# A change to a kernel

A Trainium2 kernel in raw Bass. Each change is traced through the code before it is run; then its result is given, and at the end why.

## The inputs

The reference program's inputs, by name, type and shape:

~~~text
L0_attn_x: float32 [4, 256, 256]
L0_attn_Wq: float32 [256, 256]
L0_attn_Wk: float32 [256, 128]
L0_attn_Wv: float32 [256, 128]
L0_attn_Wo: float32 [256, 256]
L0_attn_lam_q1: float32 [8]
L0_attn_lam_k1: float32 [8]
L0_attn_lam_q2: float32 [8]
L0_attn_lam_k2: float32 [8]
L0_attn_g: float32 [16]
L0_ffn_router_w: float32 [8, 256]
L0_ffn_gate_up_proj: float32 [8, 256, 1024]
L0_ffn_down_proj: float32 [8, 512, 256]
L0_ffn_shared_gate_w: float32 [256, 512]
L0_ffn_shared_up_w: float32 [256, 512]
L0_ffn_shared_down_w: float32 [512, 256]
~~~

## The kernel

This version passes the check below. Parts that the changes do not touch are left out, as marked.

~~~python
from contextlib import ExitStack
import math
import concourse.bass as bass
from concourse import mybir
ALU = mybir.AluOpType
ACT = mybir.ActivationFunctionType
AX_X = mybir.AxisListType.X
F32 = mybir.dt.float32
F32R = mybir.dt.float32r
BF16 = mybir.dt.bfloat16
I32 = mybir.dt.int32
U32 = mybir.dt.uint32
P = 128
BATCH, SEQ, DIM = 4, 256, 256
TILES = BATCH * SEQ // P
HALVES = SEQ // P
KC = DIM // P
EXPERTS, INNER = 8, 512
SHARED = EXPERTS
FC = INNER // P
ROUTED_MAX = TILES + EXPERTS - 1
ROUTED_SLOTS = ROUTED_MAX + 1
HEADS, KV_HEADS = 16, 8
QSUB, KSUB = 2 * HEADS, 2 * KV_HEADS
HD = DIM // HEADS // 2
VD = 2 * HD
SLOT = 32
GROUPS = QSUB // 4
SPAN = 3 * P
LN_EPS, RMS_EPS = 1e-5, 1e-6
LAMBDA_INIT = 0.8 - 0.6 * math.exp(-0.3 * 12)
ALL_GROUPS = BATCH * GROUPS
LAG_B, LAG_PV, LAG_DIF, LAG_SUM, AHEAD = 2, 3, 4, 5, 3
FIRST = 5
RING, RING_T = 8, 4
SET_OF = {("A", 0): 0, ("A", 1): 1, ("B", 0): 0, ("B", 1): 2}
ROWS_A, ROWS_B = 3 * HD, 3 * HD + 2
TURNS = TILES // 2
LESS = (0, 1, TILES, TILES + 1)
N_CONST = 16
N_SMALL, N_LATE = 2, 5 + P // VD
WARM_UP = (3, 1, 1, 1, 1, 1)
QK_LIMIT = 2.0 ** 60
N_QKV = DIM + 2 * KV_HEADS * VD
def bass_macaron(nc, x_in, wq, wk, wv, wo, lam_q1, lam_k1, lam_q2, lam_k2, g, router_t, gate_up,
# ... lines 46 to 48 left out
    with ExitStack() as ctx:
        def sb(name, shape, dt=F32):
            return ctx.enter_context(nc.sbuf_tensor(name, shape, dt))
        def sem(name):
            return ctx.enter_context(nc.semaphore(name))
        w_gu = sb("w_gu", [P, EXPERTS + 1, KC, 2 * INNER])
# ... lines 55 to 60 left out
        ident_b, mask_ts, mask_st, before = (tables[:, n, :] for n in range(4))
# ... lines 62 to 74 left out
        x_res = sb("x_res", [P, TILES, DIM])
# ... lines 76 to 81 left out
        xn_t = sb("xn_t", [P, TILES, KC, P])
# ... lines 83 to 97 left out
        tile_expert = sb("tile_expert", [P, TILES + ROUTED_SLOTS], I32)
# ... lines 99 to 101 left out
        x_t = sb("x_t", [P, KC, P])
        work = sb("work", [P, 4, INNER])
        act_g, hid = work[:, 0, :], work[:, 1, :]
        hid_t = work[:, 2, :].rearrange("p (c t) -> p c t", t=P)
# ... lines 106 to 133 left out
        ps = ctx.enter_context(nc.psum_tensor("ps", [P, 8, 512], F32))
        B_GATE, B_UP, B_HT, B_XT, B_Y, B_LOGIT, B_RANK, B_COUNT = range(8)
        B_TURN = (B_HT, B_XT)
        QKV_BANKS = (0, 1, 4, 5, 6, 7)
        B_MISC, B_O = 6, 7
        slots = nc.dram_tensor("slots", (ROUTED_SLOTS * P, DIM), F32).ap()
# ... lines 140 to 142 left out
        s_small = sem("small_loaded")
# ... lines 144 to 147 left out
        s_tables = sem("tables_ready")
# ... lines 149 to 159 left out
        s_turned = sem("turned_tiles_copied")
# ... lines 161 to 198 left out
                 "tile_t_ready", "gate_up_done", "silu_done", "hidden_ready", "hidden_turned",
                 "hidden_t_ready", "y_done", "y_ready", "y_stored")
        ffn = [{n: sem(f"{n}_{k}") for n in names} for k in range(2)]
        class Chain:
            def __init__(self, eng, s, base=0, passed=None):
                self.eng, self.s, self.base, self.passed, self.n = eng, s, base, passed, 0
            def step(self, ins):
                self.n += 1
                ins.then_inc(self.s, 1)
                self.eng.wait_ge(self.s, self.base + self.n)
                if self.passed is not None:
                    self.eng.sem_inc(self.passed, 1)
        def one(t, j):
            return t[:, bass.ds(j, 1), :].rearrange("p a d -> p (a d)")
        def rows_of(t, b, g, cols):
            return t[:, bass.ds((b + g // GROUPS) * HALVES, HALVES), cols]
        def attention_steps(eng, step, before_loop=None, after_scores=None):
            for u in range(FIRST):
                step(0, u)
            if before_loop is not None:
                before_loop()
            with eng.Fori(0, BATCH - 1) as b:
                for u in range(FIRST, FIRST + GROUPS):
                    step(b, u)
            for u in range(FIRST + (BATCH - 1) * GROUPS, ALL_GROUPS + LAG_SUM):
                step(0, u)
                if u == ALL_GROUPS + LAG_B - 1 and after_scores is not None:
                    after_scores()
        def qkv_bank(j):
            return QKV_BANKS[j % len(QKV_BANKS)]
        def tile_count(eng, less=0):
            at = LESS.index(less)
            return eng.value_load(n_tiles[0:1, at:at + 1], min_val=2 * TILES - less,
                                  max_val=TILES + ROUTED_MAX - less)
        @block.sync
        def _(sp):
            sp.dma_start(ident[:], ident_in).then_inc(s_ident, 16)
            for f in range(TURNS):
                sp.dma_start(x_res[:, 2 * f:2 * f + 2, :], x_rows[2 * f * P:2 * (f + 1) * P, :]
                             .rearrange("(j p) d -> p j d", p=P)).then_inc(s_x[f], 16)
            sp.dma_start(w_rt[:], router_t.rearrange("(c p) e -> p c e", p=P)).then_inc(s_small, 16)
            sp.dma_start(work[:, 0, :], tables_in.rearrange("p n m -> p (n m)")).then_inc(s_small, 16)
            sp.wait_ge(s_const, 1)
            sp.wait_ge(s_wsh, 16 * 3)
            sp.dma_start(slots.rearrange("(i p) d -> p i d", p=P),
                         zero_row[:].unsqueeze(1).to_broadcast([P, ROUTED_SLOTS, DIM]))\
                .then_inc(s_zero, 16)
            for e in range(EXPERTS):
                sp.dma_start(w_gu[:, e], gate_up[e].rearrange("(c p) f -> p c f", p=P))\
                    .then_inc(s_wex, 16)
                sp.dma_start(w_dn[:, e], down[e].rearrange("(c p) d -> p c d", p=P))\
                    .then_inc(s_wex, 16)
            for w, at in ((wq, 0), (wk, DIM), (wv, DIM + KV_HEADS * VD)):
                sp.dma_start(w_qkv[:, :, at:at + w.shape[1]], w.rearrange("(c p) n -> p c n", p=P))\
                    .then_inc(s_watt, 16)
            sp.dma_start(w_o[:], wo.rearrange("(c p) n -> p c n", p=P)).then_inc(s_watt, 16)
            sp.dma_start(rope[:], rope_in.rearrange("(i p) a d -> p i a d", p=P)).then_inc(s_late, 16)
            for n, v in enumerate((lam_q1, lam_k1, lam_q2, lam_k2)):
                sp.dma_start(lam_in[:, n, :], v.rearrange("(a d) -> a d", a=1).to_broadcast([P, HD]))\
                    .then_inc(s_late, 16)
            for h in range(P // VD):
                sp.dma_start(g_col[h * VD:(h + 1) * VD, :], g.rearrange("(d a) -> d a", a=1))\
                    .then_inc(s_late, 16)
            for k in range(2):
                s = ffn[k]
                sp.wait_ge(s["scattered"], 16 * TILES)
                sp.wait_ge(s["plan_ready"], 2)
                routed, last = tile_count(sp, TILES), tile_count(sp, TILES + 1)
                sp.dma_start(x_tile[:], slots[0:P, :]).then_inc(s["tile_loaded"], 16)
                sp.wait_ge(s["tile_turned"], 1)
                sp.dma_start(x_tile[:], slots[P:2 * P, :]).then_inc(s["tile_loaded"], 16)
                with sp.Fori(1, routed) as r:
                    sp.wait_ge(s["tile_turned"], r + 1)
                    sp.dma_start(x_tile[:], slots[bass.ds((r + 1) * P, P), :])\
                        .then_inc(s["tile_loaded"], 16)
                    sp.wait_ge(s["y_ready"], r + TILES)
                    sp.dma_start(slots[bass.ds((r - 1) * P, P), :], y_tile[:])\
                        .then_inc(s["y_stored"], 16)
                sp.wait_ge(s["y_ready"], routed + TILES)
                sp.dma_start(slots[bass.ds(last * P, P), :], y_tile[:])\
                    .then_inc(s["y_stored"], 16)
            with sp.Fori(0, TILES) as j:
                sp.wait_ge(s_res, 2 * TILES + j + 1)
                sp.dma_start(out_rows[bass.ds(j * P, P), :], one(x_res, j)).then_inc(s_out, 16)
            sp.wait_ge(s_out, 16 * TILES)
        @block.gpsimd
        def _(pool):
# ... lines 286 to 290 left out
            pool.iota(iota8[:], [[1, EXPERTS]], base=-EXPERTS, channel_multiplier=0,
                      allow_small_or_imprecise_dtypes=True).then_inc(s_const, 1)
            pool.iota(steps[:], [[1, ROUTED_MAX + 1]], base=0, channel_multiplier=0,
                      allow_small_or_imprecise_dtypes=True).then_inc(s_const, 1)
            pool.iota(steps_128[:], [[P, TILES]], base=0, channel_multiplier=0,
                      allow_small_or_imprecise_dtypes=True).then_inc(s_const, 1)
            pool.memset(blk_max[:, :, 0:1], 3e38).then_inc(s_const, 1)
            for at, less in enumerate(LESS):
                pool.memset(n_base[:, at:at + 1], float(TILES - less)).then_inc(s_const, 1)
            pool.memset(k_pad[:].bitcast(F32), 1.0).then_inc(s_const, 1)
            pool.memset(q_pad[:].bitcast(F32), 0.0).then_inc(s_const, 1)
# ... lines 302 to 305 left out
            def loop_wait(s, value):
                pool.wait_ge(s, value)
                pool.sem_inc(s_passed, 1)
            def rstd_of(n, j):
                pool.wait_ge(s_mv, n * TILES + j + 1)
                chain.step(pool.tensor_scalar(var_eps[:, j:j + 1], mean_var[:, j, 1:2], LN_EPS, None,
                                              ALU.add))
                pool.tensor_tensor(rstd[:, j:j + 1], var_eps[:, j:j + 1], minus_half[:], ALU.pow)\
                    .then_inc(s_rstd, 1)
# ... lines 315 to 342 left out
            def split(b, g):
# ... lines 344 to 351 left out
                for at in (0, 2):
                    pool.tensor_copy(q_pad[:, r, :, :, at * HD:(at + 1) * HD], q).then_inc(s_hi, 1)
                for at in (0, 1):
                    pool.tensor_copy(k_pad[:, g % RING_T, :, :, at * HD:(at + 1) * HD], k).then_inc(s_hi, 1)
                loop_wait(s_hi, (b * GROUPS + g + 1) * 5)
                pool.tensor_tensor(q_pad[:, r, :, :, HD:2 * HD], q,
# ... lines 358 to 360 left out
            def rotary():
                pool.wait_ge(s_late, 16 * N_LATE)
                low, high = slice(0, HD // 2), slice(HD // 2, HD)
                for j in range(TILES):
# ... lines 365 to 372 left out
                    for to, frm in ((low, high), (high, low)):
                        pool.tensor_tensor(rot_sin[:, j % 2, :, to], qk_in[:, j % 2, :, frm],
                                           sin[:, :, to].to_broadcast([P, QSUB + KSUB, HD // 2]),
                                           ALU.mult).then_inc(s_sin, 1)
            def split_max(b, g):
                r, m = g % RING, slice(4 * (g % RING_T), 4 * (g % RING_T) + 4)
                loop_wait(s_row, b * GROUPS + g + 1)
                pool.tensor_copy(q_pad[:, r, :, :, ROWS_A], neg_max[:, :, m]).then_inc(s_neghi, 1)
                pool.wait_ge(s_neghi, b * GROUPS + g + 1)
                pool.tensor_tensor(q_pad[:, r, :, :, ROWS_A + 1], neg_max[:, :, m],
                                   q_pad[:, r, :, :, ROWS_A].bitcast(F32), ALU.subtract)\
                    .then_inc(s_neg, 1)
            def difference(b, g):
                hd = slice(2 * (g % GROUPS) * VD, (2 * (g % GROUPS) + 2) * VD)
                o = rows_of(attn, b, g, hd).rearrange("p i (n d) -> p i n d", d=VD)
                pair = o_sc[:, g % 2].rearrange("p i (n two) d -> p i n two d", two=2)
                loop_wait(s_scaled, b * GROUPS + g + 1)
                pool.tensor_tensor(o, pair[:, :, :, 0, :], pair[:, :, :, 1, :], ALU.add)\
                    .then_inc(s_dif, 1)
                loop_wait(s_dif, b * GROUPS + g + 1)
                pool.tensor_tensor(o_sq[:, g % 2], o, o, ALU.mult).then_inc(s_sq, 1)
            def attention(b, u):
                if 0 <= u - LAG_DIF < ALL_GROUPS:
                    difference(b, u - LAG_DIF)
                if u + AHEAD < ALL_GROUPS:
                    split(b, u + AHEAD)
                if u < ALL_GROUPS:
                    split_max(b, u)
# ... lines 401 to 406 left out
            pool.wait_ge(s_vall, TILES)
            attention_steps(pool, attention)
            for j in range(TILES):
                rstd_of(2, j)
            route(1)
        @block.vector
        def _(dve):
            chain = Chain(dve, s_dve)
            def layernorm(n, arrive):
                for u in range(TILES + 3):
                    if u < TILES:
                        arrive(u)
                    j = u - 1
                    if 0 <= j < TILES:
                        if n > 0:
                            dve.wait_ge(s_res, n * TILES + j + 1 - TILES)
                        dve.bn_stats(stats[:, j, :], x_res[:, j, :]).then_inc(s_stat, 1)
                    j = u - 2
                    if 0 <= j < TILES:
                        dve.wait_ge(s_stat, n * TILES + j + 1)
                        dve.bn_aggr(mean_var[:, j, :], stats[:, j, :]).then_inc(s_mv, 1)
                    j = u - 3
                    if 0 <= j < TILES:
                        dve.wait_ge(s_rstd, n * TILES + j + 1)
                        dve.tensor_scalar(xn[:, j, :], x_res[:, j, :], mean_var[:, j, 0:1],
                                          rstd[:, j:j + 1], ALU.subtract, ALU.mult).then_inc(s_xn, 1)
            def loaded(j):
                if j % 2 == 0:
                    dve.wait_ge(s_x[j // 2], 16)
            def add_routed(k):
                def arrive(j):
                    dve.wait_ge(s_gathered[j], 16 * (k + 1))
                    dve.scalar_tensor_tensor(x_res[:, j, :], moved[:, j, :], 0.5, x_res[:, j, :],
                                             ALU.mult, ALU.add).then_inc(s_res, 1)
                return arrive
            def add_projected(j):
                dve.wait_ge(s_proj, j + 1)
                dve.tensor_tensor(x_res[:, j, :], x_res[:, j, :], ps[:, j % 2, 0:DIM], ALU.add)\
                    .then_inc(s_res, 1)
            def choose(k):
                s = ffn[k]
                full = [P, TILES, EXPERTS]
                logits = ps[:, B_LOGIT, 0:TILES * EXPERTS].rearrange("p (t e) -> p t e", e=EXPERTS)
                dve.wait_ge(s["logits_done"], 1)
                dve.tensor_reduce(top[:], logits, AX_X, ALU.max).then_inc(s["top_ready"], 1)
                dve.wait_ge(s["top_ready"], 1)
                chain.step(dve.tensor_tensor(is_top[:], logits, top[:].unsqueeze(2).to_broadcast(full),
                                             ALU.is_equal))
                chain.step(dve.scalar_tensor_tensor(key[:], is_top[:], -float(EXPERTS),
                                                    iota8[:].unsqueeze(1).to_broadcast(full),
                                                    ALU.mult, ALU.add))
                chain.step(dve.tensor_reduce(pick[:], key[:], AX_X, ALU.min))
                dve.tensor_tensor(onehot_b[:], key[:], pick[:].unsqueeze(2).to_broadcast(full),
                                  ALU.is_equal).then_inc(s["onehot_ready"], 1)
            def plan(k):
                s = ffn[k]
                full = [P, TILES, EXPERTS]
                rank = ps[:, B_RANK, 0:TILES * EXPERTS].rearrange("p (t e) -> p t e", e=EXPERTS)
                dve.wait_ge(s["ranks_done"], 1)
                chain.step(dve.tensor_copy(count[:], ps[:, B_COUNT, 0:EXPERTS]))
                chain.step(dve.tensor_tensor(over[:], count[:].unsqueeze(2).to_broadcast([P, EXPERTS, TILES]),
                                             steps_128[:].unsqueeze(1).to_broadcast([P, EXPERTS, TILES]),
                                             ALU.is_gt))
                chain.step(dve.tensor_reduce(e_tiles[:], over[:], AX_X, ALU.add))
                chain.step(dve.tensor_tensor_scan(e_end[:], ones8[:], e_tiles[:], 0.0, ALU.mult, ALU.add))
                chain.step(dve.tensor_tensor(e_start[:], e_end[:], e_tiles[:], ALU.subtract))
                chain.step(dve.scalar_tensor_tensor(place, e_start[:].unsqueeze(1).to_broadcast(full),
                                                    float(P), rank, ALU.mult, ALU.add))
                chain.step(dve.tensor_tensor(place2, place, onehot_b[:], ALU.mult))
                chain.step(dve.tensor_reduce(pos[:], place2, AX_X, ALU.add))
                dve.tensor_copy(pos_u[:], pos[:]).then_inc(s["pos_ready"], 1)
                wide = [P, ROUTED_MAX + 1, EXPERTS]
                chain.step(dve.tensor_tensor(past, e_end[:].unsqueeze(1).to_broadcast(wide),
                                             steps[:].unsqueeze(2).to_broadcast(wide), ALU.is_le))
                chain.step(dve.tensor_reduce(t_exp[:], past, AX_X, ALU.add))
                dve.tensor_scalar(tile_expert[:, TILES:], t_exp[:], float(EXPERTS - 1), None,
                                  ALU.min).then_inc(s["plan_ready"], 1)
                dve.tensor_scalar(n_tiles[:], n_base[:], e_end[:, EXPERTS - 1:EXPERTS], None,
                                  ALU.add).then_inc(s["plan_ready"], 1)
            def experts(k):
                s = ffn[k]
                def shared_x(i, x):
                    dve.wait_ge(s["gate_up_done"], i)
                    dve.tensor_copy(x_t[:].rearrange("p c t -> p (c t)"), x).then_inc(s["tile_t_ready"], 1)
                def turned(i):
                    dve.wait_ge(s["tile_turned"], i - (TILES - 1))
                    dve.wait_ge(s["gate_up_done"], i)
                    dve.tensor_copy(x_t[:], ps[:, B_XT, 0:DIM].rearrange("p (c t) -> p c t", t=P))\
                        .then_inc(s["tile_t_ready"], 1)
                def hidden(i):
                    dve.wait_ge(s["silu_done"], i + 1)
                    dve.wait_ge(s["hidden_turned"], i)
                    dve.tensor_tensor(hid, act_g, ps[:, B_UP, :], ALU.mult)\
                        .then_inc(s["hidden_ready"], 1)
                def add_shared(i, x):
                    dve.wait_ge(s["y_done"], i + 1)
                    dve.scalar_tensor_tensor(x, ps[:, B_Y, 0:DIM], 0.5, x, ALU.mult, ALU.add)\
                        .then_inc(s["y_ready"], 1)
                def copy_routed(i):
                    dve.wait_ge(s["y_done"], i + 1)
                    dve.tensor_copy(y_tile[:], ps[:, B_Y, 0:DIM]).then_inc(s["y_ready"], 1)
                dve.wait_ge(s_turned, (1, 4)[k] * TURNS)
                xs = xn_t[:].rearrange("p t c m -> p t (c m)")
                dve.tensor_copy(x_t[:].rearrange("p c t -> p (c t)"), xs[:, 0, :])\
                    .then_inc(s["tile_t_ready"], 1)
                shared_x(1, xs[:, 1, :])
                hidden(0)
                choose(k)
                shared_x(2, xs[:, 2, :])
                hidden(1)
                add_shared(0, x_res[:, 0, :])
                plan(k)
                with dve.Fori(2, TILES - 1) as i:
                    shared_x(i + 1, one(xs, i + 1))
                    hidden(i)
                    add_shared(i - 1, one(x_res, i - 1))
                turned(TILES)
                hidden(TILES - 1)
                add_shared(TILES - 2, x_res[:, TILES - 2, :])
                turned(TILES + 1)
                hidden(TILES)
                add_shared(TILES - 1, x_res[:, TILES - 1, :])
                n = tile_count(dve)
                turned(TILES + 2)
                hidden(TILES + 1)
                copy_routed(TILES)
                with dve.Fori(TILES + 2, n) as i:
                    turned(i + 1)
                    hidden(i)
                    dve.wait_ge(s["y_stored"], (i - (TILES + 1)) * 16)
                    copy_routed(i - 1)
                dve.wait_ge(s["y_stored"], tile_count(dve, TILES + 1) * 16)
                dve.wait_ge(s["y_done"], n)
                dve.tensor_copy(y_tile[:], ps[:, B_Y, 0:DIM]).then_inc(s["y_ready"], 1)
            def rotary():
                def add(j):
                    dve.wait_ge(s_cos, j + 1)
                    dve.wait_ge(s_sin, 2 * (j + 1))
                    dve.tensor_tensor(q_all[:, j], rot_cos[:, j % 2, 0:QSUB], rot_sin[:, j % 2, 0:QSUB],
                                      ALU.add).then_inc(s_rot, 1)
                    twice = [P, KSUB, 2, HD]
                    dve.tensor_tensor(k_all[:, j].rearrange("p (n u d) -> p n u d", u=2, d=HD),
                                      rot_cos[:, j % 2, QSUB:].unsqueeze(2).to_broadcast(twice),
                                      rot_sin[:, j % 2, QSUB:].unsqueeze(2).to_broadcast(twice),
                                      ALU.add).then_inc(s_rot, 1)
                for j in range(TILES):
# ... lines 553 to 560 left out
                    dve.tensor_tensor(rot_cos[:, j % 2], qk_in[:, j % 2],
                                      rope[:, j % HALVES, 0:1, :].to_broadcast([P, QSUB + KSUB, HD]),
                                      ALU.mult).then_inc(s_cos, 1)
                add(TILES - 1)
            def row_max(b, g):
                m = 4 * (g % RING_T)
                for h in range(2):
                    st = SET_OF["A", h]
                    dve.wait_ge(s_ascore, (b * GROUPS + g) * 2 + h + 1)
                    dve.tensor_reduce(blk_max[:, m + 2 * h:m + 2 * h + 2, 1:4],
                                      ps[:, 2 * st:2 * st + 2, 0:SPAN].rearrange("p a (c k) -> p a c k", k=P),
                                      AX_X, ALU.max, negate=True).then_inc(s_max, 1)
                dve.wait_ge(s_max, (b * GROUPS + g) * 2 + 2)
                dve.tensor_reduce(neg_max[:, :, m:m + 4].rearrange("p i r -> p r i"),
                                  blk_max[:, m:m + 4, :].rearrange("p r (i two) -> p r i two", two=2),
                                  AX_X, ALU.min).then_inc(s_row, 1)
            def scale(b, g):
# ... lines 578 to 581 left out
                odd = o_inv[:].rearrange("p i (n two) -> p i n two", two=2)[:, :, :, 1]
                dve.tensor_scalar(odd, odd, neg_lam[:], None, ALU.mult).then_inc(s_inv, 1)
                if g >= 2:
                    dve.wait_ge(s_dif, b * GROUPS + g - 1)
# ... lines 586 to 589 left out
            def sum_squares(b, g):
                dve.wait_ge(s_sq, b * GROUPS + g + 1)
                o = o_ms[:].rearrange("p (t n) -> p t n", n=HEADS)
                dve.tensor_reduce(rows_of(o, b, g, slice(2 * (g % GROUPS), 2 * (g % GROUPS) + 2)),
                                  o_sq[:, g % 2], AX_X, ALU.add).then_inc(s_ms, 1)
            def attention(b, u):
                if u < ALL_GROUPS:
                    row_max(b, u)
                if 0 <= u - LAG_SUM < ALL_GROUPS:
                    sum_squares(b, u - LAG_SUM)
                if 0 <= u - LAG_PV < ALL_GROUPS:
                    scale(b, u - LAG_PV)
            def normalise(part):
                tiles = (range(0, TILES - HALVES), range(TILES - HALVES, TILES))[part]
                n = slice(tiles[0] * HEADS, (tiles[-1] + 1) * HEADS)
                dve.wait_ge(s_ms, (tiles[-1] + 1) * GROUPS // HALVES)
                dve.tensor_scalar(o_me[:, n], o_ms[:, n], 1.0 / VD, RMS_EPS, ALU.mult, ALU.add)\
                    .then_inc(s_mean, 1)
                dve.wait_ge(s_root, part + 1)
                chain.step(dve.reciprocal(o_rs[:, n], o_me[:, n]))
                for j in tiles:
                    o = attn[:, j, :].rearrange("p (n d) -> p n d", d=VD)
                    dve.tensor_tensor(o, o, o_rs[:, j * HEADS:(j + 1) * HEADS].unsqueeze(2)
                                      .to_broadcast([P, HEADS, VD]), ALU.mult).then_inc(s_attn, 1)
            dve.memset(tile_expert[:, 0:TILES], SHARED).then_inc(s_dve, 1)
            chain.n += 1
            layernorm(0, loaded)
            dve.wait_ge(s_const, N_CONST)
            dve.wait_ge(s_small, 16 * N_SMALL)
            dve.tensor_copy(tables[:].rearrange("p n m -> p (n m)"), work[:, 0, :]).then_inc(s_tables, 1)
            dve.tensor_copy(ident_r[:], ident[:]).then_inc(s_tables, 1)
            experts(0)
            dve.wait_ge(s_late, 16 * N_LATE)
# ... lines 623 to 640 left out
        def _(act):
            act.wait_ge(s_x[0], 16)
            halves = ((sh_gate, 0), (sh_up, INNER))
            for w, at in halves:
                act.dma_start(w_gu[:, SHARED, :, at:at + INNER], w.rearrange("(c p) f -> p c f", p=P))\
                    .then_inc(s_wsh, 16)
            act.dma_start(w_dn[:, SHARED], sh_down.rearrange("(c p) d -> p c d", p=P)).then_inc(s_wsh, 16)
            def turned(n, fills=range(TURNS)):
                for f in fills:
                    act.wait_ge(s_turn, n * TURNS + f + 1)
                    act.activation(xn_t[:, 2 * f:2 * f + 2].rearrange("p a c t -> p (a c t)"),
                                   ps[:, B_TURN[f % 2], :], ACT.Copy).then_inc(s_turned, 1)
            def experts(k):
                s = ffn[k]
                def tile(i):
                    act.wait_ge(s["gate_up_done"], i + 1)
                    act.wait_ge(s["hidden_ready"], i)
                    act.activation(act_g, ps[:, B_GATE, :], ACT.Silu).then_inc(s["silu_done"], 1)
                    act.wait_ge(s["hidden_turned"], i + 1)
                    act.wait_ge(s["y_done"], i)
                    act.activation(hid_t.rearrange("p c t -> p (c t)"), ps[:, B_HT, :], ACT.Copy)\
                        .then_inc(s["hidden_t_ready"], 1)
                tile(0)
                act.wait_ge(s["top_ready"], 1)
                act.activation(score[:], top[:], ACT.Sigmoid).then_inc(s["score_ready"], 1)
                tile(1)
                with act.Fori(2, TILES) as i:
                    tile(i)
                act.wait_ge(s["plan_ready"], 2)
                n = tile_count(act)
                with act.Fori(TILES, n) as i:
                    tile(i)
            def copy_v():
                for j in range(TILES):
                    act.wait_ge(s_clamp, j + 1)
                    act.activation(v_all[:, j, :],
                                   ps[:, qkv_bank(j), SPAN:N_QKV],
                                   ACT.Copy).then_inc(s_vall, 1)
            def roots(part):
                n = (slice(0, (TILES - HALVES) * HEADS), slice((TILES - HALVES) * HEADS, None))[part]
                act.wait_ge(s_mean, part + 1)
                act.activation(o_me[:, n], o_me[:, n], ACT.Sqrt).then_inc(s_root, 1)
            def copy_qk(b, g):
                act.wait_ge(s_fill, b * GROUPS + g + 1)
                act.activation(qk_t[:, g % RING_T].rearrange("p a t -> p (a t)"), ps[:, B_MISC, :], ACT.Copy)\
                    .then_inc(s_filc, 1)
            def copy_qm(b, g):
                act.wait_ge(s_qm, b * GROUPS + g + 1)
                act.activation(qm_t[:, g % 2, :], ps[:, B_MISC, 0:SEQ], ACT.Copy).then_inc(s_qmc, 1)
            def copy_o(b, g):
                act.wait_ge(s_pv, b * GROUPS + g + 1)
                act.activation(o_t, ps[:, B_O, 0:SEQ], ACT.Copy).then_inc(s_oc, 1)
            def exponentials(b, g):
                for h in range(2):
                    st = SET_OF["B", h]
                    act.wait_ge(s_bscore, (b * GROUPS + g) * 2 + h + 1)
                    act.activation(probs[:, (2 * g + h) % 4], ps[:, 2 * st:2 * st + 2, 0:SPAN],
                                   ACT.Exp, scale=HD ** -0.5).then_inc(s_exp, 1)
            def attention(b, u):
                if 0 <= u - LAG_B < ALL_GROUPS:
                    copy_qm(b, u - LAG_B)
                if 0 <= u - LAG_PV < ALL_GROUPS:
                    copy_o(b, u - LAG_PV)
                if 0 <= u - LAG_B < ALL_GROUPS:
                    exponentials(b, u - LAG_B)
                if u + 2 < ALL_GROUPS:
                    copy_qk(b, u + 2)
# ... lines 708 to 722 left out
        def _(pe):
            def turn(n, src, ready, fills=range(TURNS)):
                for f in fills:
                    ready(f)
                    if n * TURNS + f >= 2:
                        pe.wait_ge(s_turned, n * TURNS + f - 1)
                    for m in range(2 * KC):
                        j, c = 2 * f + m // KC, m % KC
                        ins = pe.transpose(ps[:, B_TURN[f % 2], m * P:(m + 1) * P],
                                           src[:, j, c * P:(c + 1) * P], ident[:])
                    ins.then_inc(s_turn, 1)
            def ln_ready(n):
                return lambda f: pe.wait_ge(s_xn, n * TILES + 2 * f + 2)
            def logits(k):
                s = ffn[k]
                if k == 0:
                    pe.wait_ge(s_small, 16 * N_SMALL)
                for j in range(TILES):
                    for c in range(KC):
                        ins = pe.matmul(ps[:, B_LOGIT, j * EXPERTS:(j + 1) * EXPERTS], xn_t[:, j, c, :],
                                        w_rt[:, c, :], start=(c == 0), stop=(c == KC - 1))
                ins.then_inc(s["logits_done"], 1)
            def ranks(k):
                s = ffn[k]
                if k == 0:
                    pe.wait_ge(s_const, N_CONST)
                    pe.wait_ge(s_tables, 2)
                pe.wait_ge(s["onehot_ready"], 1)
                for d in range(TILES):
                    pe.matmul(ps[:, B_RANK, d * EXPERTS:TILES * EXPERTS], before if d == 0 else ones_b[:],
                              onehot_b[:, 0:TILES - d].rearrange("p t e -> p (t e)"),
                              start=(d == 0), stop=(d == TILES - 1), skip_group_check=True)
                for j in range(TILES):
                    ins = pe.matmul(ps[:, B_COUNT, 0:EXPERTS], ones_b[:], onehot_b[:, j, :],
                                    start=(j == 0), stop=(j == TILES - 1))
                ins.then_inc(s["ranks_done"], 1)
            def experts(k):
                s = ffn[k]
                def turn_x(i):
                    pe.wait_ge(s["tile_loaded"], (i - (TILES - 1)) * 16)
                    pe.wait_ge(s["tile_t_ready"], i)
                    for c in range(KC):
                        ins = pe.transpose(ps[:, B_XT, c * P:(c + 1) * P], x_tile[:, c * P:(c + 1) * P],
                                           ident[:])
                    ins.then_inc(s["tile_turned"], 1)
                def gate_up_of(i, w):
                    pe.wait_ge(s["tile_t_ready"], i + 1)
                    pe.wait_ge(s["hidden_ready"], i)
                    for h, bank in enumerate((B_GATE, B_UP)):
                        for c in range(KC):
                            ins = pe.matmul(ps[:, bank, :], x_t[:, c, :], w(c, h),
                                            start=(c == 0), stop=(c == KC - 1))
                    ins.then_inc(s["gate_up_done"], 1)
                def turn_hidden(i):
                    pe.wait_ge(s["hidden_ready"], i + 1)
                    pe.wait_ge(s["hidden_t_ready"], i)
                    for c in range(FC):
                        ins = pe.transpose(ps[:, B_HT, c * P:(c + 1) * P], hid[:, c * P:(c + 1) * P],
                                           ident[:])
                    ins.then_inc(s["hidden_turned"], 1)
                def down_of(i, w):
                    pe.wait_ge(s["hidden_t_ready"], i + 1)
                    pe.wait_ge(s["y_ready"], i)
                    for c in range(FC):
                        ins = pe.matmul(ps[:, B_Y, 0:DIM], hid_t[:, c, :], w(c),
                                        start=(c == 0), stop=(c == FC - 1))
                    ins.then_inc(s["y_done"], 1)
                def shared_gu(c, h):
                    return w_gu[:, SHARED, c, h * INNER:(h + 1) * INNER]
                def shared_dn(c):
                    return w_dn[:, SHARED, c, :]
                def gu(e):
                    return lambda c, h: w_gu[:, bass.ds(e, 1), c, h * INNER:(h + 1) * INNER]\
                        .rearrange("p a n -> p (a n)")
                def dn(e):
                    return lambda c: w_dn[:, bass.ds(e, 1), c, :].rearrange("p a n -> p (a n)")
                if k == 0:
                    pe.wait_ge(s_wsh, 16 * 3)
                pe.wait_ge(s_turned, (1, 4)[k] * TURNS)
                gate_up_of(0, shared_gu)
                logits(k)
                turn_hidden(0)
                def shared_tile(i, last=False, with_ranks=False):
                    gate_up_of(i, shared_gu)
                    if with_ranks:
                        ranks(k)
                    down_of(i - 1, shared_dn)
                    if last:
                        turn_x(TILES)
                    turn_hidden(i)
                shared_tile(1, with_ranks=True)
                with pe.Fori(2, TILES - 1) as i:
                    shared_tile(i)
                shared_tile(TILES - 1, last=True)
                pe.wait_ge(s["plan_ready"], 2)
                if k == 0:
                    pe.wait_ge(s_wex, 16 * 2 * EXPERTS)
                n = tile_count(pe)
                e_before, e_now, e_next = (pe.alloc_register(f"expert_{name}_{k}")
                                           for name in ("before", "now", "next"))
                pe.reg_mov(e_before, SHARED)
                pe.reg_load(e_now, tile_expert[0:1, TILES:TILES + 1])
                with pe.Fori(TILES, n) as i:
                    gate_up_of(i, gu(pe.snap(e_now, min_val=0, max_val=EXPERTS)))
                    pe.reg_load(e_next, tile_expert[0:1, bass.ds(i + 1, 1)])
                    turn_x(i + 1)
                    down_of(i - 1, dn(pe.snap(e_before, min_val=0, max_val=EXPERTS)))
                    pe.reg_mov(e_before, e_now)
                    pe.reg_mov(e_now, e_next)
                    turn_hidden(i)
                down_of(tile_count(pe, 1), dn(pe.snap(e_before, min_val=0, max_val=EXPERTS)))
            def qkv(f):
                for j in (2 * f, 2 * f + 1):
                    pe.wait_ge(s_turned, TURNS + f + 1)
                    if j >= len(QKV_BANKS):
                        pe.wait_ge(s_vall, j - len(QKV_BANKS) + 1)
                    for c in range(KC):
                        ins = pe.matmul(ps[:, qkv_bank(j), :], xn_t[:, j, c, :], w_qkv[:, c, :],
                                        start=(c == 0), stop=(c == KC - 1))
                    ins.then_inc(s_qkv, 1)
            def scores(b, kind, g, h):
                st = SET_OF[kind, h]
# ... lines 845 to 850 left out
                for part in range(2):
                    for m in range(2):
# ... lines 853 to 864 left out
                        ins = pe.matmul(o, w, x, start=False, stop=True, skip_group_check=True)
                ins.then_inc(s_ascore if kind == "A" else s_bscore, 1)
            def turn_pads(g, keys):
                for i in range(HALVES):
                    pad = k_pad[:, g % RING_T, i] if keys else q_pad[:, g % RING, i]
                    w = pad.rearrange("p n s -> p (n s)")
                    at = (HALVES * keys + i) * P
                    ins = pe.matmul(ps[:, B_MISC, at:at + P], w, ident_r[:], start=True, stop=True,
                                    skip_group_check=True)
                return ins
            def turn_qk(b, g):
                pe.wait_ge(s_pad, (b * GROUPS + g + 1) * 2)
                if g >= 1:
                    pe.wait_ge(s_filc, b * GROUPS + g)
                turn_pads(g, 0)
                turn_pads(g, 1).then_inc(s_fill, 1)
            def p_v(b, g):
                pe.wait_ge(s_exp, (b * GROUPS + g) * 2 + 2)
                if g >= 1:
                    pe.wait_ge(s_scaled, b * GROUPS + g)
                for i in range(HALVES):
                    for r in range(4):
                        pr = probs[:, (2 * g + r // 2) % 4, r % 2, :]
                        ins = pe.matmul(ps[SLOT * r:SLOT * (r + 1), B_O, i * P:SEQ], v_pad[:, g % RING, i, :],
                                        pr[:, 0:SEQ] if i == 0 else pr[:, SEQ:SPAN],
                                        start=(i == 0), stop=(i == 1), skip_group_check=True)
                ins.then_inc(s_pv, 1)
            def turn_o(b, g):
                pe.wait_ge(s_oc, b * GROUPS + g + 1)
                for i in range(HALVES):
                    ins = pe.transpose(ps[:, B_O, SEQ + i * P:SEQ + (i + 1) * P], o_t[:, i * P:(i + 1) * P],
                                       ident[:])
                ins.then_inc(s_ot, 1)
            def attention(b, u):
                g_b, g_pv = u - LAG_B, u - LAG_PV
# ... lines 900 to 934 left out
            def full_clock(n):
                for _ in range(n):
                    pe.matmul(ps[:, 2 * SET_OF["A", 0], :], ident[:], w_gu[:, SHARED, 0, 0:INNER],
                              start=True, stop=True)
            def turn_attn(fills):
                turn(2, attn, lambda f: pe.wait_ge(s_attn, 2 * f + 2), fills)
            def project(tiles):
                pe.wait_ge(s_wo, 1)
                for j in tiles:
                    pe.wait_ge(s_turned, 2 * TURNS + j // 2 + 1)
                    if j >= 2:
                        pe.wait_ge(s_res, TILES + j - 1)
                    for c in range(KC):
                        ins = pe.matmul(ps[:, j % 2, 0:DIM], xn_t[:, j, c, :], w_o[:, c, :],
                                        start=(c == 0), stop=(c == KC - 1))
                    ins.then_inc(s_proj, 1)
            pe.wait_ge(s_ident, 16)
            turn(0, xn, ln_ready(0))
# ... lines 953 to 968 left out
_INS = ["L0_attn_x", "L0_attn_Wq", "L0_attn_Wk", "L0_attn_Wv", "L0_attn_Wo", "L0_attn_lam_q1",
# ... lines 970 to 972 left out
def _constants():
    import numpy as np
    at = np.arange(P)
    hidden = np.float32(-3e38)
    tables = np.stack([np.eye(P), np.where(at[None, :] > at[:, None], hidden, 0.0),
                       np.where(at[:, None] > at[None, :], hidden, 0.0),
                       at[:, None] < at[None, :]], axis=1).astype(np.float32)
    freq = (1.0 / 10000.0 ** (np.arange(0, HD, 2, dtype=np.float32) / HD)).astype(np.float32)
    angle = np.arange(SEQ, dtype=np.float32)[:, None] * freq[None, :]
    cos, sin = np.cos(angle), np.sin(angle)
    rope = np.stack([np.concatenate([cos, cos], 1), np.concatenate([sin, -sin], 1)], axis=1)
    return {"ident": np.eye(P, dtype=np.float32), "tables": tables, "rope": rope.astype(np.float32)}
def kernel(**inputs):
# ... lines 986 to 994 left out
    for name, a in given.items():
        a = _np.ascontiguousarray(a)
        arrays[f"in_{name}_dram"] = a
        args.append(nc.dram_tensor(f"in_{name}_dram", a.shape, _mybir.dt.from_np(a.dtype), kind="ExternalInput").ap())
    args.append(nc.dram_tensor("out_0_dram", (BATCH, SEQ, DIM), F32, kind="ExternalOutput").ap())
# ... lines 1000 to 1003 left out
~~~

## The check

Each version is built for the chip and then run in the instruction-level simulator with its race detector on. The run must end, and the outputs must be finite and agree with the reference within bounds. A version can fail by a data race, a semaphore race, a deadlock, NaN or inf, wrong values, a read of memory that it has not written, or a refusal by the build. The simulator fills memory that was never written with NaN and refuses most reads of bytes that still belong to an earlier tile.

## Change 1, to the kernel above

~~~diff
--- before.py
+++ after.py
@@ -413,7 +413,7 @@
         def _(dve):
             chain = Chain(dve, s_dve)
             def layernorm(n, arrive):
-                for u in range(TILES + 3):
+                for u in range(TILES + 4):
                     if u < TILES:
                         arrive(u)
                     j = u - 1
@@ -425,7 +425,7 @@
                     if 0 <= j < TILES:
                         dve.wait_ge(s_stat, n * TILES + j + 1)
                         dve.bn_aggr(mean_var[:, j, :], stats[:, j, :]).then_inc(s_mv, 1)
-                    j = u - 3
+                    j = u - 4
                     if 0 <= j < TILES:
                         dve.wait_ge(s_rstd, n * TILES + j + 1)
                         dve.tensor_scalar(xn[:, j, :], x_res[:, j, :], mean_var[:, j, 0:1],
@@ -485,17 +485,22 @@
                                   ALU.add).then_inc(s["plan_ready"], 1)
             def experts(k):
                 s = ffn[k]
-                def shared_x(i, x):
-                    dve.wait_ge(s["gate_up_done"], i)
-                    dve.tensor_copy(x_t[:].rearrange("p c t -> p (c t)"), x).then_inc(s["tile_t_ready"], 1)
+                def shared_hidden(i):
+                    dve.wait_ge(s["silu_done"], i + 1)
+                    if not (isinstance(i, int) and i == 0):
+                        dve.wait_ge(s["y_done"], i)
+                    dve.tensor_tensor(hid_t.rearrange("p c t -> p (c t)"), act_g, ps[:, B_UP, :], ALU.mult)\
+                        .then_inc(s["hidden_t_ready"], 1)
                 def turned(i):
                     dve.wait_ge(s["tile_turned"], i - (TILES - 1))
-                    dve.wait_ge(s["gate_up_done"], i)
+                    if not (isinstance(i, int) and i == TILES):
+                        dve.wait_ge(s["gate_up_done"], i)
                     dve.tensor_copy(x_t[:], ps[:, B_XT, 0:DIM].rearrange("p (c t) -> p c t", t=P))\
                         .then_inc(s["tile_t_ready"], 1)
                 def hidden(i):
                     dve.wait_ge(s["silu_done"], i + 1)
-                    dve.wait_ge(s["hidden_turned"], i)
+                    if not (isinstance(i, int) and i == TILES):
+                        dve.wait_ge(s["hidden_turned"], i - TILES)
                     dve.tensor_tensor(hid, act_g, ps[:, B_UP, :], ALU.mult)\
                         .then_inc(s["hidden_ready"], 1)
                 def add_shared(i, x):
@@ -505,24 +510,15 @@
                 def copy_routed(i):
                     dve.wait_ge(s["y_done"], i + 1)
                     dve.tensor_copy(y_tile[:], ps[:, B_Y, 0:DIM]).then_inc(s["y_ready"], 1)
-                dve.wait_ge(s_turned, (1, 4)[k] * TURNS)
-                xs = xn_t[:].rearrange("p t c m -> p t (c m)")
-                dve.tensor_copy(x_t[:].rearrange("p c t -> p (c t)"), xs[:, 0, :])\
-                    .then_inc(s["tile_t_ready"], 1)
-                shared_x(1, xs[:, 1, :])
-                hidden(0)
+                shared_hidden(0)
                 choose(k)
-                shared_x(2, xs[:, 2, :])
-                hidden(1)
+                shared_hidden(1)
                 add_shared(0, x_res[:, 0, :])
                 plan(k)
-                with dve.Fori(2, TILES - 1) as i:
-                    shared_x(i + 1, one(xs, i + 1))
-                    hidden(i)
+                with dve.Fori(2, TILES) as i:
+                    shared_hidden(i)
                     add_shared(i - 1, one(x_res, i - 1))
                 turned(TILES)
-                hidden(TILES - 1)
-                add_shared(TILES - 2, x_res[:, TILES - 2, :])
                 turned(TILES + 1)
                 hidden(TILES)
                 add_shared(TILES - 1, x_res[:, TILES - 1, :])
@@ -654,21 +650,32 @@
                 s = ffn[k]
                 def tile(i):
                     act.wait_ge(s["gate_up_done"], i + 1)
-                    act.wait_ge(s["hidden_ready"], i)
+                    if isinstance(i, int) and i == TILES:
+                        act.wait_ge(s["hidden_t_ready"], i)
+                    else:
+                        act.wait_ge(s["hidden_ready"], i - TILES)
                     act.activation(act_g, ps[:, B_GATE, :], ACT.Silu).then_inc(s["silu_done"], 1)
-                    act.wait_ge(s["hidden_turned"], i + 1)
+                    act.wait_ge(s["hidden_turned"], i - (TILES - 1))
                     act.wait_ge(s["y_done"], i)
                     act.activation(hid_t.rearrange("p c t -> p (c t)"), ps[:, B_HT, :], ACT.Copy)\
                         .then_inc(s["hidden_t_ready"], 1)
-                tile(0)
+                def shared_silu(i):
+                    act.wait_ge(s["gate_up_done"], i + 1)
+                    if not (isinstance(i, int) and i == 0):
+                        act.wait_ge(s["hidden_t_ready"], i)
+                    act.activation(act_g, ps[:, B_GATE, :], ACT.Silu).then_inc(s["silu_done"], 1)
+                if k == 0:
+                    act.wait_ge(s_tables, 1)
+                shared_silu(0)
                 act.wait_ge(s["top_ready"], 1)
                 act.activation(score[:], top[:], ACT.Sigmoid).then_inc(s["score_ready"], 1)
-                tile(1)
+                shared_silu(1)
                 with act.Fori(2, TILES) as i:
-                    tile(i)
+                    shared_silu(i)
                 act.wait_ge(s["plan_ready"], 2)
                 n = tile_count(act)
-                with act.Fori(TILES, n) as i:
+                tile(TILES)
+                with act.Fori(TILES + 1, n) as i:
                     tile(i)
             def copy_v():
                 for j in range(TILES):
@@ -760,21 +767,36 @@
                 s = ffn[k]
                 def turn_x(i):
                     pe.wait_ge(s["tile_loaded"], (i - (TILES - 1)) * 16)
-                    pe.wait_ge(s["tile_t_ready"], i)
+                    if not (isinstance(i, int) and i == TILES):
+                        pe.wait_ge(s["tile_t_ready"], i - TILES)
                     for c in range(KC):
                         ins = pe.transpose(ps[:, B_XT, c * P:(c + 1) * P], x_tile[:, c * P:(c + 1) * P],
                                            ident[:])
                     ins.then_inc(s["tile_turned"], 1)
                 def gate_up_of(i, w):
-                    pe.wait_ge(s["tile_t_ready"], i + 1)
-                    pe.wait_ge(s["hidden_ready"], i)
+                    pe.wait_ge(s["tile_t_ready"], i - (TILES - 1))
+                    if isinstance(i, int) and i == TILES:
+                        pe.wait_ge(s["hidden_t_ready"], i)
+                    else:
+                        pe.wait_ge(s["hidden_ready"], i - TILES)
                     for h, bank in enumerate((B_GATE, B_UP)):
                         for c in range(KC):
                             ins = pe.matmul(ps[:, bank, :], x_t[:, c, :], w(c, h),
                                             start=(c == 0), stop=(c == KC - 1))
                     ins.then_inc(s["gate_up_done"], 1)
+                def shared_gate_up(i, x):
+                    if not (isinstance(i, int) and i == 0):
+                        pe.wait_ge(s["hidden_t_ready"], i)
+                    for h, bank in enumerate((B_GATE, B_UP)):
+                        for f in range(FC):
+                            at = h * INNER + f * P
+                            for c in range(KC):
+                                ins = pe.matmul(ps[:, bank, f * P:(f + 1) * P],
+                                                w_gu[:, SHARED, c, at:at + P], x[:, c * P:(c + 1) * P],
+                                                start=(c == 0), stop=(c == KC - 1), skip_group_check=True)
+                    ins.then_inc(s["gate_up_done"], 1)
                 def turn_hidden(i):
-                    pe.wait_ge(s["hidden_ready"], i + 1)
+                    pe.wait_ge(s["hidden_ready"], i - (TILES - 1))
                     pe.wait_ge(s["hidden_t_ready"], i)
                     for c in range(FC):
                         ins = pe.transpose(ps[:, B_HT, c * P:(c + 1) * P], hid[:, c * P:(c + 1) * P],
@@ -787,8 +809,6 @@
                         ins = pe.matmul(ps[:, B_Y, 0:DIM], hid_t[:, c, :], w(c),
                                         start=(c == 0), stop=(c == FC - 1))
                     ins.then_inc(s["y_done"], 1)
-                def shared_gu(c, h):
-                    return w_gu[:, SHARED, c, h * INNER:(h + 1) * INNER]
                 def shared_dn(c):
                     return w_dn[:, SHARED, c, :]
                 def gu(e):
@@ -799,30 +819,29 @@
                 if k == 0:
                     pe.wait_ge(s_wsh, 16 * 3)
                 pe.wait_ge(s_turned, (1, 4)[k] * TURNS)
-                gate_up_of(0, shared_gu)
+                xs = xn_t[:].rearrange("p t c m -> p t (c m)")
+                shared_gate_up(0, xs[:, 0, :])
                 logits(k)
-                turn_hidden(0)
-                def shared_tile(i, last=False, with_ranks=False):
-                    gate_up_of(i, shared_gu)
-                    if with_ranks:
-                        ranks(k)
+                shared_gate_up(1, xs[:, 1, :])
+                ranks(k)
+                down_of(0, shared_dn)
+                with pe.Fori(2, TILES) as i:
+                    shared_gate_up(i, one(xs, i))
                     down_of(i - 1, shared_dn)
-                    if last:
-                        turn_x(TILES)
-                    turn_hidden(i)
-                shared_tile(1, with_ranks=True)
-                with pe.Fori(2, TILES - 1) as i:
-                    shared_tile(i)
-                shared_tile(TILES - 1, last=True)
+                turn_x(TILES)
                 pe.wait_ge(s["plan_ready"], 2)
                 if k == 0:
                     pe.wait_ge(s_wex, 16 * 2 * EXPERTS)
                 n = tile_count(pe)
                 e_before, e_now, e_next = (pe.alloc_register(f"expert_{name}_{k}")
                                            for name in ("before", "now", "next"))
-                pe.reg_mov(e_before, SHARED)
-                pe.reg_load(e_now, tile_expert[0:1, TILES:TILES + 1])
-                with pe.Fori(TILES, n) as i:
+                pe.reg_load(e_before, tile_expert[0:1, TILES:TILES + 1])
+                pe.reg_load(e_now, tile_expert[0:1, TILES + 1:TILES + 2])
+                gate_up_of(TILES, gu(pe.snap(e_before, min_val=0, max_val=EXPERTS)))
+                turn_x(TILES + 1)
+                down_of(TILES - 1, shared_dn)
+                turn_hidden(TILES)
+                with pe.Fori(TILES + 1, n) as i:
                     gate_up_of(i, gu(pe.snap(e_now, min_val=0, max_val=EXPERTS)))
                     pe.reg_load(e_next, tile_expert[0:1, bass.ds(i + 1, 1)])
                     turn_x(i + 1)
~~~

### Trace

1. Hunks in order.
- `layernorm`: the `xn` write moves from lag 3 to lag 4; range becomes `TILES + 4`. Touches `xn`, `x_res`, `rstd`, `mean_var`, `s_rstd`, `s_xn`.
- DVE `experts`: `shared_x` goes, and with it the `s_turned` wait. `shared_hidden` writes `hid_t` and increments `hidden_t_ready`. `turned` and `hidden` serve routed tiles only; the `hidden_turned` wait is rebased.
- ACT `experts`: `shared_silu` added, `tile` rebased, a new `s_tables` wait, `tile(TILES)` peeled.
- PE: `shared_gate_up` writes banks 0 and 1 transposed, straight from `xn_t`; `turn_x`, `gate_up_of`, `turn_hidden` rebased; first routed tile peeled; expert registers start at entries 8 and 9 of `tile_expert`.

2. Layernorm trips. TILES = 8, so u runs 0..11 and `j = u - 4` covers 0..7. At u=4 j=0 waits `s_rstd` ≥ n·8+1; at u=11 j=7 waits n·8+8. Every intermediate is indexed by j, so a longer lag overwrites nothing. Could the lag starve a producer? The printed arrivals wait on `s_x`, `s_gathered` or `s_proj`, and `project` waits on `s_res`, not `s_xn`. No cycle appears; the final PE order (953 to 968) is left out.

3. Is the transposed product the right one? Stationary is `w_gu[:, SHARED, c, at:at + P]`: dim chunk c on partitions, 128 inner columns. Moving is `x[:, c * P:(c + 1) * P]`: dim chunk c by 128 tokens. The output is inner by token, at columns f·128..f·128+127. `hid_t` reads as `p (c t)`, so column block f becomes `hid_t[:, f, :]`, inner chunk f by tokens, which `down_of` uses against `w_dn[:, SHARED, c, :]`, loaded as `(c p) d`. Layout agrees; silu and product are elementwise.

4. Four groups share one bank, each with `start=(c == 0)`. The Trainium skill's PSUM page says a first matmul clears written-bits over the whole 2 KiB bank on its quadrants, but not data. Here group f finishes both c trips before group f+1 starts. For f=1, c=0 clears f=0's bits, but nothing accumulates there again; f=1's own c=1 finds its bit set and adds. The totals hold. 4·128 fp32 = 2048 bytes, one bank.

5. What replaces the removed DVE gate at the first shared tile? PE waits `s_wsh` 48 for k=0 and `s_turned` (1,4)[k]·4, so all 8 tiles of `xn_t` exist under that name. For k=1, banks 0 and 1 were read by `add_projected`. The last `s_turned` follows `s_xn` of every tile, which follows `s_rstd`, `s_mv`, `s_stat`, and `bn_stats` waits on `s_res`. Those readers are finished.

6. `act_g` is `work[:, 0, :]`, into which SP loads the tables for k=0. PE no longer waits on DVE's `tile_t_ready`, so could Silu overwrite the tables before the copy? `act.wait_ge(s_tables, 1)` is met by the first increment, carried by `tensor_copy(tables...)` out of `work[:, 0, :]`; the second increment comes later from the same in-order engine. Covered by that line.

7. Shared trips, first ones.
- PE: `shared_gate_up(0)`, gate_up_done 1, `logits`, then `shared_gate_up(1)` waits `hidden_t_ready` 1.
- ACT: Silu 0, silu_done 1; waits `top_ready`, Sigmoid; Silu 1 waits gate_up_done 2 and hidden_t_ready 1.
- DVE: `shared_hidden(0)` waits silu_done 1, gives hidden_t_ready 1; `choose`; `shared_hidden(1)` waits silu_done 2 and y_done 1.
- PE: `ranks` waits `onehot_ready`, given by `choose` before `shared_hidden(1)`; `down_of(0)` waits hidden_t_ready 1, gives y_done 1. `add_shared(0)` gives y_ready 1, then `plan` waits `ranks_done`, issued earlier. No circular wait.
`hidden_t_ready` i means DVE has read `act_g` and bank 1, after ACT read bank 0, so it protects both banks and `act_g`.

8. Middle and last shared trips. i=4: gate_up waits hidden_t_ready 4; `down_of(3)` waits hidden_t_ready 4 and y_ready 3; DVE `shared_hidden(4)` waits silu_done 5 and y_done 4, so `hid_t` is no longer read; `add_shared(3)` waits y_done 4 and gives y_ready 4. i=7: `down_of(6)` gives y_done 7; `shared_hidden(7)` gives hidden_t_ready 8; `add_shared(6)` gives y_ready 7.

9. Handover.
- PE `turn_x(8)`: tile_loaded 16, no `tile_t_ready` wait. Bank 3's former reader was ACT's `turned`, covered by `s_turned`. tile_turned 1.
- DVE `turned(8)`: tile_turned 1, writes `x_t`, which no shared tile reads now; tile_t_ready 1.
- PE `gate_up_of(8)`: tile_t_ready 1, hidden_t_ready 8; gate_up_done 9. `turn_x(9)`: tile_loaded 32, tile_t_ready 1; tile_turned 2.
- DVE `turned(9)`: tile_turned 2, gate_up_done 9; tile_t_ready 2. `hidden(8)`: silu_done 9; hidden_ready 1.
- PE `down_of(7)`: hidden_t_ready 8, y_ready 7; y_done 8. `turn_hidden(8)`: hidden_ready 1, hidden_t_ready 8; hidden_turned 1.
- ACT `tile(8)`: gate_up_done 9, hidden_t_ready 8, Silu, hidden_turned 1, y_done 8, writes `hid_t`; hidden_t_ready 9.
DVE sits in `turned(9)` before `add_shared(7)`, but PE reaches `turn_x(9)` without needing y_ready 8. Closed without a cycle.

10. Two engines now increment `hidden_t_ready`. Can a wait be met by the wrong one? DVE gives exactly eight. ACT's first increment comes after its own wait for `hidden_t_ready` 8, so the values 1..8 are DVE's and 9 onward ACT's.

11. Routed loop. PE i=9: `gate_up_of` waits tile_t_ready 2 and hidden_ready 1; `turn_x(10)` waits tile_loaded 48 and tile_t_ready 2; `down_of(8)` waits hidden_t_ready 9 and y_ready 8 with e_before = entry 8; then e_before becomes entry 9, e_now entry 10. `turn_hidden(9)` waits hidden_ready 2. DVE: `turned(10)` waits tile_turned 3, gate_up_done 10; `hidden(9)` waits hidden_turned 1; `copy_routed(8)` waits y_done 9. ACT i=9 waits hidden_ready 1 and hidden_turned 2. Last trip i=n−1: `turn_x(n)` is load routed+1, matching SP's two loads plus routed−1 in its loop. The final `down_of(n−1)` uses e_before = entry n−1. Maximum n is 23, and index 23 is inside the 24 columns. n is at least 16, so the loop from 9 is never empty.

12. Second call, k=1. Semaphores are per k. `xn_t`'s later writer, ACT `turned`, waits `s_turn` from PE transposes issued after the shared matmuls; the Trainium skill says matmuls complete in program order. `work[:, 2, :]` is rewritten by DVE only after silu_done, downstream of all earlier PE work.

13. Operand legality. The new DVE product takes one PSUM input (bank 1) and one SBUF input, output SBUF. `one(xs, i)` feeds the moving operand at a dynamic offset, as the expert weights do in `gu`. `place` and `past` in `plan` have left-out definitions; `route` is left out, so its waits cannot be checked.

14. Weighing. No count disagrees and no printed buffer is left open. The riskiest new access is Silu's early write of `act_g` over the tables, closed by `act.wait_ge(s_tables, 1)`; next is the shared `hidden_t_ready`, closed by ACT's wait at 8. The residual risk is in the left-out lines. The forecast is a pass.

Verdict before the run: it passes the check (chance of passing: 87 in 100).

### Result

The version passed the check.

## Why change 1 passed

A near version failed with a data race:

~~~text
RaceCondition: Single-core race (core 0)
WRITE(work) without proper synchronization with prior op READ(work) which is DVE instruction #26, but this WRITE is only synchronized with DVE instructions through #25.
Prior Instruction I-1151 : DVE TensorCopy wait:S[small_loaded]>=32 out=[dt.bfloat16@tables_set:[[512, 128], [1, 512]]] in=[dt.float32@work_set:[[2048, 128], [1, 512]]]  update:S[tables_ready]++1
Current Instruction I-2054 : ACT Activation wait:S[gate_up_done_0]>=1 out=[dt.float32@work_set:[[2048, 128], [1, 512]]] in=[dt.float32@ps_set:[[4096, 128], [1, 512]], 0, 1, 0] func=ActivationFunctionType.Silu  update:S[silu_done_0]++1
~~~

From that version to this one:

~~~diff
--- before.py
+++ after.py
@@ -665,4 +665,6 @@
                         act.wait_ge(s["hidden_t_ready"], i)
                     act.activation(act_g, ps[:, B_GATE, :], ACT.Silu).then_inc(s["silu_done"], 1)
+                if k == 0:
+                    act.wait_ge(s_tables, 1)
                 shared_silu(0)
                 act.wait_ge(s["top_ready"], 1)
~~~

For the first call the float tables land in `work[:, 0, :]`, the same bytes as `act_g`, and DVE copies them out with `dve.tensor_copy(tables[:]...)`. In the kernel before the change, PE's first gate/up matmul waited for `tile_t_ready`, which DVE incremented in `experts(0)`, after that copy in its queue. So ACT's first Silu, which writes `act_g`, came after the copy through gate_up_done.

The change feeds PE straight from `xn_t`, and that DVE link goes. `act.wait_ge(s_tables, 1)`, placed before `shared_silu(0)` when `k == 0`, supplies the order directly. The tables copy carries the first increment of `s_tables`; the second belongs to the later copy on the same strict-FIFO engine.

The near version lacks just those two lines. Its message names the pair: I-1151, DVE TensorCopy reading work and incrementing tables_ready, and I-2054, ACT Silu writing work after a wait on gate_up_done_0 alone, synchronized with DVE only through #25 while the copy is #26. The rule, from the message, is that a write must be ordered after the prior read of the same bytes.

The remaining hand-offs hold in the printed code: `hidden_t_ready` protects both banks and `act_g`, and ACT adds to it only after its own wait at 8.

The trace in hindsight. The forecast was right. Step 6 decided it: it asked whether Silu could overwrite the tables and closed on `act.wait_ge(s_tables, 1)`, the line whose absence gave the race. Recounting steps 2 and 7 to 11 finds no disagreement: eight DVE increments before ACT's first, routed + 1 loads, entry index at most 23. Step 13 left `place`, `past` and `route` open, and step 2 the final PE order; the pass settles those for this check only. A run on a chip: not run.

To carry over. When a change lets one engine skip a hand-off through another, list what else that hand-off ordered, especially a buffer used first as a staging area under another name, and find the wait that now orders its first overwrite.
